# A change to a kernel

A Trainium2 kernel in raw Bass. Each change is traced through the code before it is run; then its result is given, and at the end why.

## The inputs

From the reference program:

~~~python
kernel_name = 'mk_adaln_ffn_d1_seqx_r2_a35757'
_drawn_inputs = setup_inputs
def setup_inputs(seed: int=0):
    np.random.seed(seed)
    _w = jnp.asarray
    def _rec_inputs():
        import jax
        import jax.numpy as jnp
        _rk = jax.random.key(seed)
        x = 0.5 + 0.2887 * jax.random.normal(jax.random.fold_in(_rk, 1), (8, 1024, 512), jnp.float32)
        _lenS = 1024 - jax.random.randint(jax.random.fold_in(_rk, 7), (8,), 0, max(1, 1024 // 4) + 1, jnp.int32)
        _lenS2 = 1024 - jax.random.randint(jax.random.fold_in(_rk, 8), (8,), 0, max(1, 1024 // 4) + 1, jnp.int32)
        condB_zX = jax.random.uniform(jax.random.fold_in(_rk, 11), (8,), jnp.float32, 0.0, 0.983423)
        condB_zY = jax.random.uniform(jax.random.fold_in(_rk, 12), (8,), jnp.float32, 0.0, 0.979075)
        condB_zR = jax.random.uniform(jax.random.fold_in(_rk, 13), (8,), jnp.float32, 0.0, 0.9968)
        return (x, condB_zX, condB_zY, condB_zR)
    x, condB_zX, condB_zY, condB_zR = _rec_inputs()
    def _L0_cond_setup():
        import jax, jax.numpy as jnp
        import numpy as np
        key = jax.random.key(seed)
        k1, k2, k3, k4 = jax.random.split(key, 4)
        B, H, W = (64, 512, 512)
        return {'y': jax.random.uniform(k1, (B, H, W), dtype=jnp.float32), 'zX': jax.random.uniform(k2, (B, 1), dtype=jnp.float32), 'zY': jax.random.uniform(k3, (B, 1), dtype=jnp.float32), 'zR': jax.random.uniform(k4, (B, 1), dtype=jnp.float32), 'dx': 1, 'dy': 1}
    _L0_cond_all = _L0_cond_setup()
    _L0_cond_in = {k: v for k, v in _L0_cond_all.items() if k in ()}
    del _L0_cond_all
    def _L0_ffn_setup():
        import jax, jax.numpy as jnp
        import numpy as np
        LORA_DIM = 16
        LORA_TOKEN_INDEX = 1
        B, S, D, H = (4, 1024, 512, 2048)
        key = jax.random.key(seed)
        ks = jax.random.split(key, 6)
        x = jax.random.normal(ks[0], (B, S, D), dtype=jnp.float32)
        W1 = jax.random.normal(ks[1], (H, D), dtype=jnp.float32) * 0.02
        b1 = jnp.zeros((H,), dtype=jnp.float32)
        W2 = jax.random.normal(ks[2], (D, H), dtype=jnp.float32) * 0.02
        b2 = jnp.zeros((D,), dtype=jnp.float32)
        scale = jnp.asarray(0.001, dtype=jnp.float32)
        return {'x': x, 'W1': W1, 'b1': b1, 'W2': W2, 'b2': b2, 'scale': scale}
    _L0_ffn_all = _L0_ffn_setup()
    _L0_ffn_in = {k: v for k, v in _L0_ffn_all.items() if k in ('W1', 'b1', 'W2', 'b2', 'scale')}
    del _L0_ffn_all
    return {'x': x, 'condB_zX': condB_zX, 'condB_zY': condB_zY, 'condB_zR': condB_zR, 'L0_ffn_W1': _L0_ffn_in['W1'], 'L0_ffn_b1': _L0_ffn_in['b1'], 'L0_ffn_W2': _L0_ffn_in['W2'], 'L0_ffn_b2': _L0_ffn_in['b2'], 'L0_ffn_scale': _L0_ffn_in['scale']}
def setup_inputs(seed=0):
    import zlib
    import numpy as np
    out = dict(_drawn_inputs(seed))
    spreads = {'L0_ffn_b1': (0.0, 0.1), 'L0_ffn_b2': (0.0, 0.1)}
    factors = {'condB_zR': 3.461}
    for name, (base, spread) in spreads.items():
        noise = np.random.default_rng([zlib.crc32(name.encode()), seed]).standard_normal(out[name].shape)
        drawn = base * np.exp(spread * noise) if base else spread * noise
        out[name] = jnp.asarray(drawn.astype(out[name].dtype))
    for name, factor in factors.items():
        out[name] = (out[name] * factor).astype(out[name].dtype)
    return out
~~~

## The kernel

This version passes the check below. Parts that the changes do not touch are left out, as marked.

~~~python
import concourse.bass as bass
from concourse import mybir
from contextlib import ExitStack
def adaln_ffn_kernel(nc: bass.Bass, xT, x, z, w1, b1, w2, b2, scale, out):
    f32 = mybir.dt.float32
    f32r = mybir.dt.float32r
    ALU = mybir.AluOpType
    ACT = mybir.ActivationFunctionType
    B, S, D = 8, 1024, 512
    NK, NI = 16, 8
    SP, DP = S + 2, D + 2
    EP = nc.dram_tensor("ep_scratch", (B * 8, D), f32, kind="Internal").ap()
# ... lines 13 to 15 left out
    with ctx:
        def sb(name, shape, dt=f32):
            return ctx.enter_context(nc.sbuf_tensor(name, shape, dt))
        def sem(name):
            return ctx.enter_context(nc.semaphore(name))
        yh0 = sb("yh0", [128, 5, 2, 512], f32r)
        yl0 = sb("yl0", [128, 5, 2, 512], f32r)
        yh1 = sb("yh1", [128, 2, 2, 512], f32r)
        yl1 = sb("yl1", [128, 2, 2, 512], f32r)
        W2h = sb("W2h", [128, NK, 512], f32r)
        W2l = sb("W2l", [128, NK, 512], f32r)
        gh = sb("gh", [128, 2, 512], f32r)
        gl = sb("gl", [128, 2, 512], f32r)
        W1h = sb("W1h", [128, 2, 5, 256], f32r)
        W1l = sb("W1l", [128, 2, 5, 256], f32r)
        y12 = [sb("y1", [128, 4, 512]), sb("y2", [128, 4, 512])]
        SS = sb("SS", [128, 2, 512])
        X = sb("X", [128, 6, 130])
        R1 = sb("R1", [128, 2, 4, 256])
        Ts = sb("Ts", [128, 4, 256])
        UVs = sb("UVs", [128, 4, 512])
        W2s = sb("W2s", [128, 2, 512])
        xr = sb("xr", [128, 4, 512])
        EB1 = sb("EB1", [128, 256])
        EB2 = sb("EB2", [128, 4, 128])
        XS = sb("XS", [128, 6, 18])
        SC = sb("SC", [128, 2, 4, 8])
        b1t = sb("b1t", [128, NK])
        scr = sb("scr", [128, 4, 8])
        wz = sb("wz", [128, 256], mybir.dt.bfloat16)
        junk = sb("junk", [128, 1])
        zt = sb("zt", [128, B, 3])
        zc = sb("zc", [128, 2, B])
        zn = sb("zn", [64, 6])
        po = [ctx.enter_context(nc.psum_tensor(f"po{t}", [128, 512], f32)) for t in range(4)]
        ph = [ctx.enter_context(nc.psum_tensor(f"ph{t}", [128, 512], f32)) for t in range(4)]
        y1, y2 = y12
        N = xr[0:64, 0:3, :]
        nW = xr[0:64, 3, :]
        nA = Ts[0:64, 0:2, :].rearrange("p a q -> p (a q)")
        nB = Ts[0:64, 2:4, :].rearrange("p a q -> p (a q)")
        class Mark:
            def __init__(self, sem_, value=None):
                self.sem, self.value = sem_, value
        class Engine:
            def __init__(self, name):
                self.sem, self.plan = sem(name), []
            def put(self, when, emit, *after):
                mark = Mark(self.sem)
                self.plan.append((when, len(self.plan), emit, after, mark))
                return mark
            def settle(self):
                self.plan.sort(key=lambda q: q[:2])
                n = 0
                for _, _, emit, _, mark in self.plan:
                    if mark.value is None:
                        n += 1
                        mark.value = n
            def run(self, e):
                seen = {}
                for _, _, emit, after, mark in self.plan:
                    for m in after:
                        if isinstance(m, tuple):
                            m = m[0][m[1]]
                        if m is not None and seen.get(m.sem.name, 0) < m.value:
                            e.wait_ge(m.sem, m.value)
                            seen[m.sem.name] = m.value
                    ins = emit(e)
                    if mark.sem is self.sem:
                        ins.then_inc(self.sem, 1)
        class Slot:
            def __init__(self, name):
                self.sem, self.count = sem(name), 0
            def dma(self, eng, when, pairs, *after, **kw):
                self.count += 16 * len(pairs)
                mark = Mark(self.sem, self.count)
                def emit(e):
                    for dst, src in pairs:
                        e.dma_start(dst, src, **kw).then_inc(self.sem, 16)
                eng.plan.append((when, len(eng.plan), emit, after, mark))
                return mark
# ... lines 97 to 103 stand in the diff
        d_us = [Slot("d_us"), Slot("d_vs")]
        d_uv = [Slot(f"d_uv{i}") for i in range(4)]
        d_w = [Slot(f"d_w{i}") for i in range(2)]
        d_xr, d_xa = Slot("d_xr"), Slot("d_xa")
# ... lines 108 to 114 stand in the diff
            return lambda t: bass.AP(t.tensor, d0, list(dims))
        class Marks(dict):
            def at(self, b, *rest):
                return (self, (b, *rest)) if 0 <= b < B else None
        loE, loL, l2E, l2L = Marks(), Marks(), Marks(), Marks()
        hiE, hiL = Marks(), Marks()
        p1, p2, p6, p5, p3, p7, p4 = Marks(), Marks(), Marks(), Marks(), Marks(), Marks(), Marks()
        c11, c22, c21, cpP, cpU, cpV = Marks(), Marks(), Marks(), Marks(), Marks(), Marks()
        stU, stV, ldU, ldV = Marks(), Marks(), Marks(), Marks()
        loB, loT, loQ, tops, stT, ldQ, outer = Marks(), Marks(), Marks(), Marks(), Marks(), Marks(), Marks()
# ... lines 125 to 131 stand in the diff
        k_z = d_z.dma(sp, us(1.0), [(zt[:, :, :].rearrange("p b i -> p (b i)"),
                                     bass.AP(z.tensor, 0, [[0, 128], [1, 24]]))])
        k_N = d_N.dma(sp, us(0.0), [(N, bass.AP(x.tensor, 0, [[S * D, 8], [2 * D, 8], [D, 3], [1, D]]))])
        k_zn = d_zn.dma(sp, us(1.1), [(zn[:, 0:3], bass.AP(z.tensor, 0, [[3, 8], [0, 8], [1, 3]])),
                                      (zn[:, 5:6], bass.AP(scale.tensor, 0, [[0, 64], [1, 1]]))])
# ... lines 137 to 149 stand in the diff
        m_na = pool.put(us(6.0), lambda e: e.tensor_tensor(nA, N[:, 0, :], N[:, 2, :], ALU.add), k_N)
        dve.put(us(6.0), lambda e: e.tensor_tensor(nB[:, 1:511], N[:, 1, 0:510], N[:, 1, 2:512], ALU.add), k_N)
        dve.put(us(6.1), lambda e: e.tensor_scalar(nB[:, 0:1], N[:, 1, 1:2], 2.0, None, ALU.mult))
        m = dve.put(us(6.2), lambda e: e.tensor_scalar(nB[:, 511:512], N[:, 1, 510:511], 2.0, None, ALU.mult))
        m2 = dve.put(us(6.3), lambda e: e.tensor_tensor(nW, nW, N[:, 1, :], ALU.mult), m_nw)
        m = dve.put(us(6.4), lambda e: e.scalar_tensor_tensor(nW, nB, zn[:, 0:1], nW, ALU.mult, ALU.add), m2)
        m = dve.put(us(6.5), lambda e: e.scalar_tensor_tensor(nW, nA, zn[:, 1:2], nW, ALU.mult, ALU.add), m, m_na)
# ... lines 157 to 165 stand in the diff
            o, tb = SC[:, b % 2, :, :], scr[:, :, :]
            a = dve.put(when, lambda e: e.tensor_scalar(o, cen, zc[:, 0, b:b + 1], zc[:, 1, b:b + 1],
                                                        ALU.mult, ALU.add), k, m_zc,
                        w2fold.at(b - 2, 15), outer.at(b - 2, 7))
            c = dve.put(when + .1, lambda e: e.tensor_tensor(tb, XS[:, 0:4, 2:17:2], XS[:, 2:6, 2:17:2], ALU.add))
            a = dve.put(when + .2, lambda e: e.tensor_tensor(o, o, cen, ALU.mult), a)
            a = dve.put(when + .3, lambda e: e.scalar_tensor_tensor(o, tb, zt[:, b, 0:1], o, ALU.mult, ALU.add), a)
            c = dve.put(when + .4, lambda e: e.tensor_tensor(tb, XS[:, 1:5, 1:16:2], XS[:, 1:5, 3:18:2], ALU.add), a)
# ... lines 174 to 180 stand in the diff
            four = lambda a: a.rearrange("p (c s) -> p c s", c=4)
            if b:
                T = t0(b - 1, 0, 0) + 30 + 51 * n
                s, pair = 0, SS
                w = [T + a for a in (-4, 19, 29, 37, 43, 47, 51)]
                free_y = [addS.at(b - 1, "S4"), opd.at(b - 1, 1), opd.at(b - 1, 4)] if h == 0 \
# ... lines 187 to 202 stand in the diff
                                                                       ALU.add))
            a = act.put(w[3], lambda e: e.activation(y_, x_[:, 1:5, 1:129], ACT.Identity, bias=zc[:, 1, b:b + 1],
                                                     scale=zc[:, 0, b:b + 1]), kx, m_zc, *free_y)
            ymul[b, n] = a = dve.put(w[4], lambda e: e.tensor_tensor(y_, y_, x_[:, 1:5, 1:129], ALU.mult), a)
            a = dve.put(w[5], lambda e: e.scalar_tensor_tensor(y_, sd, zt[:, b, 0:1], y_, ALU.mult, ALU.add), a, md)
            ytile[b, n] = dve.put(w[6], lambda e: e.scalar_tensor_tensor(y_, st, zt[:, b, 1:2], y_,
# ... lines 209 to 258 stand in the diff
            past = (b, i - 1) if i else (b - 1, 7)
            m = pool.put(w[3], lambda e: e.tensor_tensor(
                Ts[:, 0:4:2, :], R1[:, f, 0:1, :].broadcast_to([128, 2, 256]), R1[:, f, 1:3, :], ALU.subtract),
                k, stT.at(*past), loT.at(*past), m_ep)
            m = pool.put(w[4], lambda e: e.tensor_tensor(Ts[:, 1, :], Ts[:, 0, :], R1[:, f, 2, :], ALU.subtract), m)
            tops[b, i] = m = pool.put(w[5], lambda e: e.tensor_tensor(Ts[:, 3, :], Ts[:, 1, :], R1[:, f, 3, :],
                                                                        ALU.add), m)
            stT[b, i] = d_ts.dma(sp, w[6], [(TD[i].rearrange("p (a q) -> p a q", a=2), Ts[:, 2:4, :])], m,
                                 ldQ.at(b - 1, i))
            free = p3.at(b, i - 2) if i > 1 else p4.at(b - 1, 0 if i == 0 else 7)
            a = act.put(w[7], lambda e: e.activation(W1h[:, f, 0:3, :], R1[:, f, 1:4, :], ACT.Copy), k, free)
            loB[b, i] = dve.put(w[8], lambda e: e.tensor_tensor(
                W1l[:, f, 0:3, :], R1[:, f, 1:4, :], W1h[:, f, 0:3, :].bitcast(f32), ALU.subtract), a)
            a = act.put(w[9], lambda e: e.activation(W1h[:, f, 3:5, :], Ts[:, 0:2, :], ACT.Copy), m, free)
            loT[b, i] = dve.put(w[10], lambda e: e.tensor_tensor(
                W1l[:, f, 3:5, :], Ts[:, 0:2, :], W1h[:, f, 3:5, :].bitcast(f32), ALU.subtract), a)
        def blk1(i):
            return (0, 0) if i == 0 else (1, 0 if i % 2 else 2)
        def w1_second(b, i):
            T, s = t0(b, 1, i), i % 2
            f, o = blk1(i)
            stage = R1[:, 1, 2 * s:2 * s + 2, :]
            free = [loB.at(b, 7), loT.at(b, 7)] if i < 2 else [loQ.at(b, i - 2)]
            k = ldQ[b, i] = d_t[s].dma(sp, T - 62, [(stage, TD[i].rearrange("p (a q) -> p a q", a=2))], stT.at(b, i), *free)
            a = act.put(T - 34, lambda e: e.activation(W1h[:, f, o:o + 2, :], stage, ACT.Copy), k,
                        p3.at(b, 6) if i == 0 else p3.at(b, 7) if i < 3 else p4.at(b, i - 2))
            loQ[b, i] = dve.put(T - 29, lambda e: e.tensor_tensor(
                W1l[:, f, o:o + 2, :], stage, W1h[:, f, o:o + 2, :].bitcast(f32), ALU.subtract), a)
        def w2_when(b, n):
            return t0(b - 1, 1, 0) + 180 + 35 * n if b else 54 * (n // 2) + (6 if n % 2 == 0 else 34)
        k_e2 = {}
        def w2_tile(b, n):
            k, when, s = n ^ 1, w2_when(b, n), n % 2
# ... lines 292 to 303 stand in the diff
                    W2s[:, s, 128 * a:128 * a + 128], ALU.mult, ALU.add), kd, k_e2[b, jk], scal.at(b))
            w2fold[b, n] = m
            done = l2E if k % 2 == 0 else l2L
            m = act.put(when + 13, lambda e: e.activation(W2h[:, k, :], W2s[:, s, :], ACT.Copy), m,
                        done.at(b - 1, 1, k // 2))
            w2lo[b, n] = dve.put(when + 19, lambda e: e.tensor_tensor(
                W2l[:, k, :], W2s[:, s, :], W2h[:, k, :].bitcast(f32), ALU.subtract), m)
        def product(when, bank, f, blk, yh, yl, s, first, *after):
            def emit(e):
                for c in range(2):
                    wc = slice(128 * c, 128 * c + 128)
                    e.matmul(bank[:, :], W1h[:, f, blk, wc], yh[:, s, c, :], start=first and c == 0, stop=False,
                             skip_group_check=not first)
                    e.matmul(bank[:, :], W1h[:, f, blk, wc], yl[:, s, c, :], start=False, stop=False,
                             skip_group_check=not first)
                    mm = e.matmul(bank[:, :], W1l[:, f, blk, wc], yh[:, s, c, :], start=False, stop=c == 1,
                                  skip_group_check=not first)
                return mm
            return pe.put(when, emit, *after)
        def layer2(when, b, h, i, late, tt):
            k = 2 * i + (1 if late == h else 0)
            k = 2 * i + 1 if (late, h) in ((0, 0), (1, 1)) else 2 * i
            def emit(e):
                for t in tt:
                    st = slice(128 * t, 128 * t + 128)
                    first, last = i == 0 and late == 0, i == NI - 1 and late == 1
                    e.matmul(po[t][:, :], gh[:, late, st], W2h[:, k, :], start=first, stop=False)
                    e.matmul(po[t][:, :], gh[:, late, st], W2l[:, k, :], start=False, stop=False)
                    mm = e.matmul(po[t][:, :], gl[:, late, st], W2h[:, k, :], start=False, stop=last)
                return mm
            after = [(loL if late else loE).at(b, h, i), w2lo.at(b, k ^ 1)]
            if i == 0 and late == 0:
                bb, hh = (b, 0) if h else (b - 1, 1)
                after += [ev.at(bb, hh, t) for t in tt]
            return pe.put(when, emit, *after)
        def gelu(b, h, i, late, bank, when, *after):
            k = 2 * i + 1 if (late, h) in ((0, 0), (1, 1)) else 2 * i
            m = act.put(when[0], lambda e: e.activation(bank[:, :], bank[:, :], ACT.Gelu, bias=b1t[:, k:k + 1]),
                        k_b1, *after)
            past = (b, h, i - 1) if i else (b, 0, 7) if h else (b - 1, 1, 7)
            a = act.put(when[1], lambda e: e.activation(gh[:, late, :], bank[:, :], ACT.Copy), m,
                        (l2L if late else l2E).at(*past))
            (loL if late else loE)[b, h, i] = dve.put(when[2], lambda e: e.tensor_tensor(
                gl[:, late, :], bank[:, :], gh[:, late, :].bitcast(f32), ALU.subtract), a)
        def half0(b, i):
            T, f = t0(b, 0, i), i % 2
            X, Y = ph[f], ph[2 + f]
            g = (b - 1, 1, i + 4)
            fx = [loE.at(b, 0, i - 2), loL.at(b, 0, i - 2)] if i > 1 else \
                [loL.at(b - 1, 1, 4 + i), loE.at(b - 1, 1, 6 + i)]
            fy = [loE.at(b, 0, i - 2)] if i > 1 else [loL.at(b - 1, 1, 6 + i), loE.at(b - 1, 1, 4 + i)]
# ... lines 355 to 373 stand in the diff
            gelu(b, 0, i, 1, X, (T + 55, T + 58, T + 64), p3.at(b, i))
        def half1(b, i):
            T = t0(b, 1, i)
            su, sv = ((1, 0), (2, 3))[i % 2]
            Z, Q = ph[i % 4], ph[(i + 2) % 4]
            f, o = blk1(i)
            free = c21.at(b, i - 2) if i > 1 else (stU.at(b, 7), stV.at(b, 7))[i]
            ldU[b, i] = d_uv[su].dma(sp, T - (26 if i else 14), [(UVs[:, su, :], UV[i, 0])], stU.at(b, i), free)
            free = c22.at(b, i - 2) if i > 1 else (c11.at(b, 7), c22.at(b - 1, 7))[i]
            ldV[b, i] = d_uv[sv].dma(sp, T - 30, [(UVs[:, sv, :], UV[i, 1])], stV.at(b, i), free)
            fz = [loE.at(b, 0, i + 4), loL.at(b, 0, i + 6)] if i < 2 else [loE.at(b, 0, i + 4), loE.at(b, 1, i - 2)] if i < 4 \
                else [loL.at(b, 1, i - 4), loE.at(b, 1, i - 2)]
            m = p7[b, i] = product(T, Z, f, o, yh1, yl1, 0, True, loQ.at(b, i), opd.at(b, 5), *fz)
            c22[b, i] = dve.put(T + 6, lambda e: e.tensor_tensor(Q[:, :], Z[:, :], UVs[:, sv, :], ALU.add),
                                m, ldV.at(b, i), loE.at(b, 0, i + 6) if i < 2 else loL.at(b, 1, i - 2))
            m = p4[b, i] = product(T + 18, Z, f, o + 1, yh1, yl1, 1, False, loQ.at(b, i), opd.at(b, 6), c22.at(b, i))
            c21[b, i] = dve.put(T + 24, lambda e: e.tensor_tensor(Z[:, :], Z[:, :], UVs[:, su, :], ALU.add),
                                m, ldU.at(b, i))
            gelu(b, 1, i, 0, Q, (T + 11, T + 18.5, T + 23), c22.at(b, i))
            gelu(b, 1, i, 1, Z, (T + 29, T + 36.5, T + 41), c21.at(b, i))
        def l2_of(b, h, i, T, h_next):
            spots = (12, 21, 24, 27) if h_next == 0 else (6, 9, 12, 15)
            for t in range(4):
                l2E[b, h, i] = layer2(T + spots[t], b, h, i, 0, [t])
            w = T + (36 if h_next == 0 else 24)
            if i < NI - 1:
                l2L[b, h, i] = layer2(w, b, h, i, 1, [0, 1, 2, 3])
            else:
                for t in range(4):
                    l2L[b, h, i] = m = layer2(w + 3 * t, b, h, i, 1, [t])
                    ev[b, h, t] = dve.put(w + 3 * t + 3, lambda e, t=t: e.tensor_tensor(
                        xr[:, t, :], po[t][:, :], xr[:, t, :], ALU.add), m, ldX.at(b, h))
                    stO[b, h, t] = d_o[t].dma(sp, w + 3 * t + 6, [(
                        out[b, 512 * h + 128 * t:512 * h + 128 * t + 128, :], xr[:, t, :])], ev.at(b, h, t))
        def load_x(b, h):
            when = t0(b, 1, 5) if h else t0(b, 0, 2)
            bb, hh = (b, 0) if h else (b - 1, 1)
            k = d_xr.dma(sp, when, [(xr[:, :, :], bass.AP(x.tensor, (b * S + 512 * h) * D,
                                                         [[D, 128], [128 * D, 4], [1, D]]))],
                         k_ep, *[stO.at(bb, hh, t) for t in range(4)],
                         addS.at(b, "S2") if h == 0 else addS.at(b + 1, "S2"),
# ... lines 415 to 425 stand in the diff
            past = (b - 1, 1, 7)
            load_x(b, 0)
            for i in range(NI):
                w1_pair(b, i)
                for n in range(2 * i, 2 * i + 2):
                    w2_tile(b, n)
                half0(b, i)
                if past[0] >= 0:
                    l2_of(*past, t0(b, 0, i), 0)
                past = (b, 0, i)
            if b + 1 < B:
                scalars(b + 1, t0(b, 1, 0) - 20)
                for n in range(8):
                    stencil(b + 1, n)
            for i in range(NI):
                w1_second(b, i)
            if b + 1 < B:
                operands(b + 1)
            load_x(b, 1)
            for i in range(NI):
                half1(b, i)
                l2_of(*past, t0(b, 1, i), 1)
                past = (b, 1, i)
        l2_of(*past, t0(B, 0, 0), 1)
        for q in (pe, act, dve, pool, sp):
            q.settle()
        block = ctx.enter_context(nc.Block())
        @block.sync
        def _(e):
            sp.run(e)
            for t in range(4):
                e.wait_ge(d_o[t].sem, d_o[t].count)
        @block.gpsimd
        def _(e):
            pool.run(e)
        @block.tensor
        def _(e):
            pe.run(e)
        @block.scalar
        def _(e):
            act.run(e)
        @block.vector
        def _(e):
            dve.run(e)
_INS = ["xT", "x", "z", "w1", "b1", "w2", "b2", "scale"]
def kernel(x, condB_zX, condB_zY, condB_zR, L0_ffn_W1, L0_ffn_b1, L0_ffn_W2, L0_ffn_b2, L0_ffn_scale):
    import numpy as _np
    import concourse.bacc as _bacc
    from concourse import mybir as _mybir
    from concourse.bass_utils import run_bass_kernel_spmd as _run
    x = _np.asarray(x)
    w1 = _np.asarray(L0_ffn_W1).reshape(4, 128, 4, 128, 4).transpose(0, 2, 3, 4, 1).reshape(8, 2, 128, 2, 2, 128)
    w1 = w1.transpose(0, 2, 3, 1, 4, 5).reshape(8, 128, 1024)
    w2 = _np.asarray(L0_ffn_W2).reshape(512, 4, 128, 4).transpose(1, 3, 2, 0).reshape(16, 128, 512)
    xT = _np.pad(x.transpose(0, 2, 1), ((0, 0), (1, 1), (1, 1)), mode="reflect")
    data = {
        "xT": xT, "x": x, "z": _np.stack([condB_zX, condB_zY, condB_zR], axis=1),
        "w1": w1, "b1": L0_ffn_b1, "w2": w2, "b2": L0_ffn_b2, "scale": _np.asarray(L0_ffn_scale).reshape(1),
    }
    nc = _bacc.Bacc("TRN2", target_bir_lowering=False, num_devices=1)
    arrays, args = {}, []
    for name in _INS:
        a = _np.ascontiguousarray(data[name])
        arrays[f"in_{name}_dram"] = a
        args.append(nc.dram_tensor(f"in_{name}_dram", a.shape, _mybir.dt.from_np(a.dtype), kind="ExternalInput").ap())
    args.append(nc.dram_tensor("out_0_dram", (8, 1024, 512), _mybir.dt.float32, kind="ExternalOutput").ap())
    adaln_ffn_kernel(nc, *args)
    r = _run(nc, [arrays], core_ids=[0])
    return r.results[0]["out_0_dram"]
~~~

## The check

Each version is built for the chip and then run in the instruction-level simulator with its race detector on. The run must end, and the outputs must be finite and agree with the reference within bounds. A version can fail by a data race, a semaphore race, a deadlock, NaN or inf, wrong values, a read of memory that it has not written, or a refusal by the build. The simulator fills memory that was never written with NaN and refuses most reads of bytes that still belong to an earlier tile.

## Change 1, to the kernel above

~~~diff
--- before.py
+++ after.py
@@ -97,7 +97,7 @@
         pe, act, dve, pool, sp = [Engine(n) for n in ("s_pe", "s_act", "s_dve", "s_pool", "s_sp")]
         d_z, d_zn, d_N, d_b1, d_ep = [Slot(n) for n in ("d_z", "d_zn", "d_N", "d_b1", "d_ep")]
         d_xs, d_e1, d_e2 = Slot("d_xs"), Slot("d_e1"), Slot("d_e2")
-        d_x = [Slot(f"d_x{i}") for i in range(4)]
+        d_x = [Slot(f"d_x{i}") for i in range(5)]
         d_r = [Slot(f"d_r{i}") for i in range(2)]
         d_t = [Slot(f"d_t{i}") for i in range(2)]
         d_ts = Slot("d_ts")
@@ -108,7 +108,7 @@
         d_o = [Slot(f"d_o{t}") for t in range(4)]
         U = 0.2267
         def us(a):
-            return (a - 40) / U
+            return (a - 36) / U
         def t0(b, h, i):
             return 720 * b + (432 + 36 * i if h else 54 * i)
         def sub(d0, *dims):
@@ -125,7 +125,7 @@
         w2lo, w2hi, w2fold = Marks(), Marks(), Marks()
         ev, stO, ldX = Marks(), Marks(), Marks()
         ytile = Marks()
-        ymul, yadd = Marks(), Marks()
+        ymul, yadd, sten = Marks(), Marks(), Marks()
         opd = Marks()
         addS = Marks()
         scal = Marks()
@@ -137,13 +137,19 @@
         k_b1 = d_b1.dma(sp, us(9.0), [(b1t[:, :].rearrange("p (j c) -> p j c", j=4),
                                        b1.rearrange("(j p c) -> p j c", j=4, c=4))])
         m_wz = pool.put(us(0.0), lambda e: e.memset(wz[:, :], 0.0))
+        m = pool.put(us(0.1), lambda e: e.memset(EB2[0:64, 2, :], 0.0))
+        m_sel = pool.put(us(0.2), lambda e: e.memset(EB2[0:1, 2, :], 1.0), m)
+        for a in range(2):
+            m_dg = pool.put(us(5 + a), lambda e, a=a: e.affine_select(
+                EB2[:, a, :], zt[:, 0, a:a + 1].broadcast_to([128, 128]), [[-1, 128]], ALU.is_equal, 0.0,
+                base=0, channel_multiplier=1), k_z)
         act.put(us(2.0), lambda e: e.activation(junk[:, :], zt[:, 0, 0:1], ACT.Gelu), k_z)
         def coefficients(when, zz, first):
             a = dve.put(when, lambda e: e.tensor_scalar(zz[3], zz[2], -1.0, None, ALU.mult), first)
             a = dve.put(when + 0.1, lambda e: e.tensor_tensor(zz[4], zz[0], zz[1], ALU.add))
             a = dve.put(when + 0.2, lambda e: e.tensor_scalar(zz[4], zz[4], -2.0, None, ALU.mult), a)
             return dve.put(when + 0.3, lambda e: e.tensor_tensor(zz[4], zz[4], zz[2], ALU.add), a)
-        m_zn = coefficients(us(5.0), [zn[:, i:i + 1] for i in range(5)], k_zn)
+        m_zn = coefficients(us(5.4), [zn[:, i:i + 1] for i in range(5)], k_zn)
         m_zc = coefficients(us(5.2), [zt[:, :, 0], zt[:, :, 1], zt[:, :, 2], zc[:, 0, :], zc[:, 1, :]], k_z)
         m_nw = act.put(us(6.0), lambda e: e.activation(nW, N[:, 1, :], ACT.Identity, bias=zn[:, 4:5],
                                                        scale=zn[:, 3:4]), k_N, m_zn)
@@ -157,9 +163,9 @@
         m_ep = dve.put(us(6.6), lambda e: e.tensor_scalar(
             N[:, 0, :].rearrange("p (c q) -> p c q", c=4), nW.rearrange("p (q c) -> p c q", c=4),
             zn[:, 5:6], None, ALU.mult), m)
-        k_ep = d_ep.dma(sp, us(11.0), [(EP[:, :], N[:, 0, :])], m_ep)
+        k_ep = d_ep.dma(sp, us(13.0), [(EP[:, :], N[:, 0, :])], m_ep)
         def scalars(b, when):
-            k = d_xs.dma(sp, when - 80 if b else us(2.5),
+            k = d_xs.dma(sp, when - 80 if b else us(1.3),
                          [(XS[:, :, :], bass.AP(xT.tensor, b * DP * SP + 1, [[4 * SP, 128], [SP, 6], [1, 18]]))],
                          scal.at(b - 1))
             cen = XS[:, 1:5, 2:17:2]
@@ -174,7 +180,23 @@
             scal[b,] = dve.put(when + .5, lambda e: e.scalar_tensor_tensor(o, tb, zt[:, b, 1:2], o,
                                                                           ALU.mult, ALU.add), c)
         halo = lambda a: a.rearrange("p a q -> p (a q)")[:, 0:780].rearrange("p (r s) -> p r s", r=6)
-        Xs = [X[:, :, :], halo(UVs[:, 0:2, :]), halo(UVs[:, 2:4, :]), halo(R1[:, 1, :, :])]
+        Xs = [X[:, :, :], halo(UVs[:, 0:2, :]), halo(UVs[:, 2:4, :]), halo(R1[:, 1, :, :]), halo(SS[:, :, :])]
+        def stencil_pe(n, s, y_, w, free_x):
+            x_, bank = Xs[s], (po[0], po[1], po[2], None, po[3], ph[1], ph[3])[n]
+            kx = d_x[s].dma(act if n < 4 else sp, w[0], [(x_, bass.AP(
+                xT.tensor, 128 * n, [[4 * SP, 128], [SP, 6], [1, 130]]))], *free_x)
+            def emit(e):
+                near = [x_[:, 0:4, 1:129], x_[:, 2:6, 1:129], x_[:, 1:5, 0:128], x_[:, 1:5, 2:130]]
+                for a, src in enumerate(near):
+                    mm = e.matmul(bank[:, :].rearrange("p (c s) -> p c s", c=4), EB2[:, a // 2, :], src,
+                                  start=a == 0, stop=a == 3)
+                return mm
+            sten[0, n] = pe.put(w[7], emit, kx, m_dg)
+            a = act.put(w[3], lambda e: e.activation(y_, x_[:, 1:5, 1:129], ACT.Identity, bias=zc[:, 1, 0:1],
+                                                     scale=zc[:, 0, 0:1]), kx, m_zc)
+            ymul[0, n] = a = dve.put(w[4], lambda e: e.tensor_tensor(y_, y_, x_[:, 1:5, 1:129], ALU.mult), a)
+            ytile[0, n] = dve.put(w[5], lambda e: e.tensor_tensor(
+                y_, bank[:, :].rearrange("p (c s) -> p c s", c=4), y_, ALU.add), a, sten.at(0, n))
         def stencil(b, n):
             h, q = divmod(n, 4)
             y_ = y12[h][:, :, 128 * q:128 * q + 128]
@@ -187,16 +209,21 @@
                     else [opd.at(b - 1, 5), opd.at(b - 1, 6)]
                 past = (b, n - 1) if n else (b - 1, 7)
                 prev = ytile.at(*past)
-                free_x = [ymul.at(*past), yadd.at(*past), ymul.at(0, 4), yadd.at(0, 4)]
+                free_x = [ymul.at(*past), yadd.at(*past), ymul.at(0, 4), sten.at(0, 4)]
             else:
-                s, pair = n % 4, SS if n % 2 == 0 else W2s
-                T = us(10 + 2.4 * n)
-                w = [us(1.2 + 0.5 * n) if n < 4 else T - 24, us(6.5 + 2.7 * n), us(7.9 + 2.7 * n), T - 5, T, T + 4, T + 8]
+                s, pair = (0, 1, 2, 3, 0, 1, 2, 4)[n], W2s
+                on_pe = n % 4 != 3
+                T = us((14.5, 17, 20.5, 18.5, 24, 27.5, 31, 29)[n])
+                w = [us((0.3, 0.5, 0.7, 0.9, 14.8, 18.4, 22, 1.1)[n]), us(9 if n == 3 else 20), us(10.5 if n == 3 else 21.5),
+                     us((8, 9, 10, 11.5, 19.5, 23.5, 27, 13)[n]), T, T + 3, T + 7, us(10 + 3.5 * (n - n // 4))]
                 free_y = []
-                prev = ytile.at(0, n - 2) if n > 1 else None
-                free_x = [ymul.at(0, n - 4), yadd.at(0, n - 4)] if n > 3 else []
+                prev = ytile.at(0, 3) if n == 7 else None
+                free_x = [ymul.at(0, n - 4), sten.at(0, n - 4)] if 3 < n < 7 else []
+                if b == 0 and on_pe:
+                    stencil_pe(n, s, y_, w, free_x)
+                    return
             x_, st, sd = Xs[s], four(pair[:, 0, :]), four(pair[:, 1, :])
-            kx = d_x[s].dma(sp, w[0], [(x_, bass.AP(xT.tensor, b * DP * SP + 128 * n,
+            kx = d_x[s].dma(act if b == 0 and n < 4 else sp, w[0], [(x_, bass.AP(xT.tensor, b * DP * SP + 128 * n,
                                                     [[4 * SP, 128], [SP, 6], [1, 130]]))], *free_x)
             md = pool.put(w[1], lambda e: e.tensor_tensor(sd, x_[:, 0:4, 1:129], x_[:, 2:6, 1:129], ALU.add), kx, prev)
             yadd[b, n] = mt = pool.put(w[2], lambda e: e.tensor_tensor(st, x_[:, 1:5, 0:128], x_[:, 1:5, 2:130],
@@ -209,50 +236,64 @@
                                                                          ALU.mult, ALU.add), a, mt)
         A11, A12, A21, A22 = y1[:, 0:2, :], y1[:, 2:4, :], y2[:, 0:2, :], y2[:, 2:4, :]
         S1 = xr[:, 0:2, :]
-        def parts(b, when, slot, src, free, *after):
+        def parts(b, when, slot, src, free, *after, cut=slice(0, 512)):
             yh, yl, s = (yh0, yl0, slot) if slot < 5 else (yh1, yl1, slot - 5)
-            a = act.put(when, lambda e: e.activation(yh[:, s, :, :], src, ACT.Copy), free, *after)
+            a = act.put(when, lambda e: e.activation(yh[:, s, :, cut], src[:, :, cut], ACT.Copy), free, *after)
             opd[b, slot] = dve.put(when + 5, lambda e: e.tensor_tensor(
-                yl[:, s, :, :], src, yh[:, s, :, :].bitcast(f32), ALU.subtract), a)
+                yl[:, s, :, cut], src[:, :, cut], yh[:, s, :, cut].bitcast(f32), ALU.subtract), a)
         def operands(b):
             T = t0(b - 1, 1, 0)
             w = [T + a for a in (-30, 4, 56, 76, 82, 104, 110, 140, 146)] if b else \
-                [us(a) for a in (22, 25, 34, 35.2, 36, 36.4, 37.5, 37.6, 39.5)]
-            lo, hi = ytile.at(b, 3), ytile.at(b, 7)
-            parts(b, w[0], 0, A11, p1.at(b - 1, 7), lo)
-            parts(b, w[1], 1, A12, p2.at(b - 1, 7), lo)
-            m1 = dve.put(w[2], lambda e: e.tensor_tensor(S1, A21, A22, ALU.add), hi, m_ep if b == 0 else None,
-                         k_ep if b == 0 else None, *[stO.at(b - 1, 0, t) for t in range(2)])
-            m3 = dve.put(w[3], lambda e: e.tensor_tensor(A21, A21, A11, ALU.subtract), hi, m1)
-            parts(b, w[4], 2, S1, p5.at(b - 1, 7), m1)
-            m2 = dve.put(w[5], lambda e: e.tensor_tensor(A11, A11, S1, ALU.subtract), opd.at(b, 0), m3)
-            parts(b, w[6], 3, A11, p6.at(b - 1, 7), m2)
-            addS[b, "S4"] = m4 = dve.put(w[7], lambda e: e.tensor_tensor(A12, A12, A11, ALU.add), opd.at(b, 1), m2)
+                [us(a) for a in (22, 23.2, 27, 28, 28.4, 28.8, 29.3, 29.6, 30)]
+            parts(b, w[0], 0, A11, p1.at(b - 1, 7), ytile.at(b, 3), ytile.at(b, 2))
+            parts(b, w[1], 1, A12, p2.at(b - 1, 7), ytile.at(b, 3), ytile.at(b, 2))
+            for q in range(1 if b else 2):
+                cut = slice(0, 512) if b else slice(256 * q, 256 * q + 256)
+                late = us(31.6) - us(27) if q else 0
+                hi = [ytile.at(b, 7), ytile.at(b, 6)] if b or q else [ytile.at(b, 4), ytile.at(b, 5)]
+                m1 = dve.put(w[2] + late, lambda e: e.tensor_tensor(S1[:, :, cut], A21[:, :, cut], A22[:, :, cut], ALU.add),
+                             *hi, *([m_ep, k_ep] if b == 0 else []), *[stO.at(b - 1, 0, t) for t in range(2)])
+                m3 = dve.put(w[3] + late, lambda e: e.tensor_tensor(A21[:, :, cut], A21[:, :, cut], A11[:, :, cut],
+                                                                    ALU.subtract), m1, ytile.at(b, 3), ytile.at(b, 2))
+                parts(b, w[4] + late, 2, S1, p5.at(b - 1, 7), m1, cut=cut)
+                m2 = dve.put(w[5] + late, lambda e: e.tensor_tensor(A11[:, :, cut], A11[:, :, cut], S1[:, :, cut],
+                                                                    ALU.subtract), opd.at(b, 0), m3)
+                parts(b, w[6] + late, 3, A11, p6.at(b - 1, 7), m2, cut=cut)
+                m4 = dve.put(w[7] + late, lambda e: e.tensor_tensor(A12[:, :, cut], A12[:, :, cut], A11[:, :, cut],
+                                                                    ALU.add), opd.at(b, 1), m2)
+                parts(b, w[8] + late, 4, A12, p3.at(b - 1, 7), m4, cut=cut)
             addS[b, "S2"] = m2
             addS[b, "S3"] = m3
-            parts(b, w[8], 4, A12, p3.at(b - 1, 7), m4)
+            addS[b, "S4"] = m4
         def operands2(b):
             T = t0(b, 0, 0)
             parts(b, T + 20 if b else T + 20, 5, A21, p7.at(b - 1, 7), addS.at(b, "S3"))
             parts(b, T + 38 if b else T + 38, 6, A22, p4.at(b - 1, 7), ytile.at(b, 7))
         def w1_pair(b, i):
             T, f, j = t0(b, 0, i), i % 2, i // 2
-            ahead = (-134, -90, -80) if b == 0 and i == 1 else (-134, -110, -100) if i == 1 else \
+            ahead = (-134, -110, -100) if i == 1 else \
                 (-150, -118, -108) if i == 2 else (-162, -120, -110)
             w = [T + a for a in (*ahead, -50, -43, -39, -30, -45, -36, -29.5, -21)] if b or i else \
-                [us(a) for a in (14, 18, 20, 25, 26.5, 27.5, 29, 24.6, 25.5, 28.2, 29)]
+                [us(a) for a in (13.5, 14, 15.8, 22, 23.4, 24.2, 25, 22, 23.5, 25, 26)]
             back = outer.at(b, i - 1) if i else outer.at(b - 1, 7)
-            k = d_e1.dma(sp, w[0], [(EB1[:, :], EP[8 * b + j:8 * b + j + 1,
-                         256 * (i % 2):256 * (i % 2) + 256].broadcast_to([128, 256]))], k_ep, back)
+            if b or i:
+                k = d_e1.dma(sp, w[0], [(EB1[:, :], EP[8 * b + j:8 * b + j + 1,
+                             256 * (i % 2):256 * (i % 2) + 256].broadcast_to([128, 256]))], k_ep,
+                             None if (b, i) == (0, 1) else back)
+                even = EB1[:, :]
+            else:
+                k = pe.put(w[0], lambda e: e.matmul(ph[2][:, 0:256], EB2[0:64, 2, :], N[:, 0, 0:256],
+                                                    start=True, stop=True), m_ep, m_sel)
+                even = ph[2][:, 0:256]
             free = [loT.at(b, i - 2), tops.at(b, i - 2)] if i > 1 else \
                 [tops.at(b - 1, 6), loT.at(b - 1, 6)] if i == 0 else [loQ.at(b - 1, 6), loQ.at(b - 1, 7)]
             free += [loB.at(b, i - 2)] if i > 1 else [loB.at(b - 1, 6)] if i == 0 else []
             if b == 0 and i < 2:
-                free += [] if i == 0 else [ymul.at(0, 7), yadd.at(0, 7)]
+                free += [] if i == 0 else [ymul.at(0, 3), yadd.at(0, 3)]
             for cd in range(4):
                 h, c = divmod(cd, 2)
                 m = act.put(w[1] + 1.7 * cd, lambda e, h=h, c=c, cd=cd: e.activation(
-                    R1[:, f, 2 * h:2 * h + 2, 128 * c:128 * c + 128], EB1[:, :].rearrange("p (a q) -> p a q", a=2),
+                    R1[:, f, 2 * h:2 * h + 2, 128 * c:128 * c + 128], even.rearrange("p (a q) -> p a q", a=2),
                     ACT.Copy, scale=SC[:, b % 2, cd, j:j + 1]), k, scal.at(b), *free)
             outer[b, i] = m
             k = d_r[f].dma(pool, w[2], [(R1[:, f, :, :].rearrange("p a q -> p (a q)"), w1[i])], m, accum_op=ALU.add)
@@ -292,12 +333,12 @@
             jk, ck = divmod(k, 4)
             past = (b, n - 1) if n else (b - 1, 15)
             if n % 4 == 0:
-                k_e2[b, jk] = d_e2.dma(sp, when - 26 if b or n else us(13), [(
+                k_e2[b, jk] = d_e2.dma(sp, when - 26 if b or n else us(31.2), [(
                     EB2[:, :, :], bass.AP(EP.tensor, (8 * b + 4) * D + jk * 128, [[0, 128], [D, 4], [1, 128]]))],
-                    k_ep, w2fold.at(*past))
+                    k_ep, w2fold.at(*past), *([sten.at(0, 6), outer.at(0, 0)] if b == 0 and n == 0 else []))
             past2 = (b, n - 2) if n > 1 else (b - 1, 14 + n)
-            kd = d_w[s].dma(sp, when - 30 if b or n else us(31), [(W2s[:, s, :], w2[k])], w2lo.at(*past2),
-                            ytile.at(0, 7) if b == 0 and n < 2 else None)
+            kd = d_w[s].dma(sp, when - 30 if b or n else us(31.3), [(W2s[:, s, :], w2[k])], w2lo.at(*past2),
+                            *([ytile.at(0, 7), ytile.at(0, 6)] if b == 0 and n < 2 else []))
             for a in range(4):
                 m = dve.put(when + 1.5 * a, lambda e, a=a: e.scalar_tensor_tensor(
                     W2s[:, s, 128 * a:128 * a + 128], EB2[:, a, :], SC[:, b % 2, ck, 4 + a:5 + a],
@@ -355,19 +396,19 @@
             m = p1[b, i] = product(T, X, f, 0, yh0, yl0, 0, True, loB.at(b, i), opd.at(b, 0), *fx)
             cpP[b, i] = act.put(T + 6, lambda e: e.activation(UVs[:, 0, :], X[:, :], ACT.Copy), m,
                                 c11.at(b, i - 1) if i else c22.at(b - 1, 6),
-                                ytile.at(0, 7) if b == 0 else None)
+                                *([ytile.at(0, 5), ytile.at(0, 6)] if b == 0 else []))
             m = p2[b, i] = product(T + 6, Y, f, 2, yh0, yl0, 1, True, loB.at(b, i), opd.at(b, 1), *fy)
             c11[b, i] = dve.put(T + 12, lambda e: e.tensor_tensor(Y[:, :], Y[:, :], UVs[:, 0, :], ALU.add),
                                 m, cpP.at(b, i))
             m = p6[b, i] = product(T + 15, X, f, 4, yh0, yl0, 3, False, loT.at(b, i), opd.at(b, 3), cpP.at(b, i))
             cpU[b, i] = act.put(T + 21, lambda e: e.activation(UVs[:, 1, :], X[:, :], ACT.Copy), m,
                                 stU.at(b, i - 1) if i else c21.at(b - 1, 6),
-                                ytile.at(0, 7) if b == 0 else None)
+                                *([ytile.at(0, 5), ytile.at(0, 6)] if b == 0 else []))
             stU[b, i] = d_us[0].dma(sp, T + 24, [(UV[i, 0], UVs[:, 1, :])], cpU.at(b, i), ldU.at(b - 1, i))
             m = p5[b, i] = product(T + 30, X, f, 3, yh0, yl0, 2, False, loT.at(b, i), opd.at(b, 2), cpU.at(b, i))
             cpV[b, i] = act.put(T + 36, lambda e: e.activation(UVs[:, 2, :], X[:, :], ACT.Copy), m,
                                 stV.at(b, i - 1) if i else c21.at(b - 1, 7),
-                                ytile.at(0, 4) if b == 0 else None)
+                                ytile.at(0, 6) if b == 0 else None)
             stV[b, i] = d_us[1].dma(sp, T + 39, [(UV[i, 1], UVs[:, 2, :])], cpV.at(b, i), ldV.at(b - 1, i))
             m = p3[b, i] = product(T + 48, X, f, 1, yh0, yl0, 4, False, loB.at(b, i), opd.at(b, 4), cpV.at(b, i))
             gelu(b, 0, i, 0, Y, (T + 23, T + 30.5, T + 37), c11.at(b, i))
@@ -415,11 +456,11 @@
                          opd.at(b, 2) if h == 0 else opd.at(b + 1, 2))
             ldX[b, h] = d_xa.dma(pool, when + 62, [(xr[:, :, :], bass.AP(b2.tensor, 0, [[0, 128], [0, 4], [1, D]]))],
                                  k, accum_op=ALU.add)
-        scalars(0, us(9))
+        scalars(0, us(13))
         for n in range(8):
             stencil(0, n)
-        pe.put(us(21), lambda e: [e.matmul(ph[3][:, 0:256], wz[:, 0:128], wz[:, :], start=True, stop=True)
-                                  for _ in range(20)][-1], m_wz, ytile.at(0, 2))
+        pe.put(us(3), lambda e: [e.matmul(ph[0][:, 0:256], wz[:, 0:128], wz[:, :], start=True, stop=True)
+                                 for _ in range(36)][-1], m_wz)
         operands(0)
         for b in range(B):
             operands2(b)
~~~

### Trace

1. Diff, in order.
   - `d_x` grows to 5 slots.
   - `us(a)` becomes `(a - 36) / U`.
   - `sten` is added to the Marks.
   - Pool writes a selector in `EB2[0:64, 2, :]` and two diagonals in `EB2[:, 0:2, :]`. `m_zn` moves to us(5.4).
   - `k_ep` moves to us(13), the first XS load to us(1.3).
   - `Xs` gains a halo over SS. `stencil_pe` uses banks po0, po1, po2, po3, ph1 and ph3.
   - `stencil` gets new times, slots and waits for b=0, and sends n = 0, 1, 2, 4, 5, 6 to `stencil_pe`.
   - `parts` gains `cut`. `operands` runs two column halves for b=0.
   - `w1_pair(0, 0)` takes its row from a matmul into ph2.
   - `k_e2`, `kd`, `cpP`, `cpU` and `cpV` change waits. `scalars(0)` moves to us(13). The warm-up goes to ph0 with 36 matmuls.

2. Diagonals. `affine_select` compares partition minus column with 0, so `EB2[:, 0, :]` becomes diag(zX of batch 0) and `EB2[:, 1, :]` diag(zY). In `stencil_pe`, `a // 2` gives 0, 0, 1, 1 over `near`, which pairs row neighbours (x_[:,0:4], x_[:,2:6]) with zX and column neighbours with zY. That matches the `sd` and `st` terms of the old path. Output is 4 x 128 = 512 fp32, one bank. Both operands are fp32 in SBUF, and TensorE writes PSUM. The matmul waits `kx, m_dg`, and `m_dg` is the second select, a later count than either memset. The values and the readiness hold.

3. Selector. `memset(EB2[0:64, 2, :], 0.0)` is followed by `memset(EB2[0:1, 2, :], 1.0)` waiting on `m`. The matmul with `N[:, 0, 0:256]` yields row 0 of EP in all 128 partitions, as the b=0, i=0 DMA did (j=0, columns 0:256). It waits `m_ep, m_sel`. ScalarE reads ph2 after `k`. Correct in content.

4. Is `xr[0:64, 0, 0:256]` overwritten by S1 before that matmul has read it? S1's write names `hi`, with `ytile[0, 4]`, whose DVE instruction waits on `sten.at(0, 4)` at us(20.5). The selector matmul is at us(13.5) on the same PE queue, and the Trainium skill states that matmuls complete in program order. That wait covers it.

5. Reused inputs. n=4 reloads X after `ymul.at(0, 0), sten.at(0, 0)`; the ScalarE read is upstream of `ymul`. n=5 and n=6 do likewise. n=7 uses the SS halo on `d_x[4]`, fresh. n=3 uses R1[:, 1], and `w1_pair(0, 1)` waits `ymul.at(0, 3), yadd.at(0, 3)`. The W2s pair of n=3 is reused by n=7 after `ytile.at(0, 3)`. `k_e2[0, 0]` waits `sten.at(0, 6)` and `outer.at(0, 0)` before replacing the diagonals and selector.

6. PSUM banks. ph1 and ph3 are read by DVE in `ytile[0, 5]` and `ytile[0, 6]`; the later products into them wait on DVE marks such as `loB.at(0, 1)`. ph2 is next written by `p2[0, 0]` after `loB.at(0, 0)`, downstream of the `outer` reads through the R1 DMA. The warm-up's ph0 is rewritten only by the same PE.

7. Queue order on DVE. `settle` sorts by `when`, and `run` emits `e.wait_ge(m.sem, m.value)` before each instruction, own-engine marks included. So a DVE entry may only name DVE marks with a smaller `when`. Computing the b=0 times, one us being 1/0.2267 = 4.411 units:
   - `ytile[0, n]` on the PE path is at `w[5]` = T + 3; n=3 and n=7 are at `w[6]` = T + 7.
   - n=0: 15.18 us; n=1: 17.68; n=2: 21.18; n=3: 20.09.
   - n=4: 24.68; n=5: 27.5 + 0.68 = 28.18; n=6: 31.68; n=7: 30.59.

8. `parts` 0 and 1: ScalarE entries at us(22) and us(23.2) wait `ytile[0, 3]` and `ytile[0, 2]`; their DVE subtractions sit at us(23.13) and us(24.33). Those marks lie earlier, so both are met.

9. Is `m1` for q=0 placed after what it waits on? It is put at `w[2] + late`, with `w[2]` = us(27) = (27 - 36)/0.2267 = -39.70 and late = 0. For b=0, q=0, `hi` is `[ytile.at(b, 4), ytile.at(b, 5)]`. `ytile[0, 5]` has T = us(27.5) = -37.49 and `w[5]` = -34.49. `m1` is therefore earlier in the DVE plan than `ytile[0, 5]`.

10. Could `seen` suppress the wait? `seen` holds only values already waited for. Every DVE mark is numbered in sorted order, so `ytile[0, 5]` carries a number above that of `m1`. Previous entries cannot have waited for it and gone on. The code thus emits a wait on `s_dve` for a count only reached by an instruction behind the wait on the same queue. No other engine increments `s_dve`: `then_inc(self.sem, 1)` uses each engine's own semaphore. Nothing can release it.

11. The second half has the same shape. `late` = 4.6/0.2267 = 20.29, so `m1` for q=1 is at -19.41. `ytile[0, 6]` is at us(31) + 3 = -22.06 + 3 = -19.06, again later, and `hi` names it. `ytile[0, 7]` at us(29) + 7 = -23.88 is in time. The version before had `m1` at us(34) against a last ytile near 28.6 us of the same scale, so this wait on a later entry arises with the new times.

12. Remaining places. `kd` for n < 2 waits `ytile` 7 and 6, which only become late because DVE stops. `cpP` and `cpU` wait `ytile` 5 and 6 and write UVs[:, 0] and UVs[:, 1], the halo of n=5; `cpV` waits `ytile` 6 for the halo of n=6. These are ScalarE waits at positive times and are consistent in themselves.

13. Weighing. The memory accesses checked are ordered by their marks. The DVE self-wait in `m1` is unconditional in the plan and independent of timing: DVE stops before `ymul[0, 5]` and `ytile[0, 5]`, after which ScalarE, PE and the stores starve. The forecast is a deadlock in the prologue of batch 0.

Verdict before the run: it deadlocks (chance of passing: 3 in 100).

### Result

The version deadlocked.

~~~text
DeadlockException: Deadlock detected!
simulate(): machine quiescent with 17 timeline(s) still parked — deadlock:
  core 0 I-12177: parked on SemWait { wait: SyncWait { sync_type: semaphore, id: 102, ant_name: Some("s_dve"), wait_mode: sem_ge_imm, wait_value: Some(40), wait_reg: None }, receive_overhead_ns: 11 }
  core 0 I-1846: parked on SemWait { wait: SyncWait { sync_type: semaphore, id: 101, ant_name: Some("s_act"), wait_mode: sem_ge_imm, wait_value: Some(32), wait_reg: None }, receive_overhead_ns: 8 }
  core 0 I-2804: parked on SemWait { wait: SyncWait { sync_type: semaphore, id: 102, ant_name: Some("s_dve"), wait_mode: sem_ge_imm, wait_value: Some(56), wait_reg: None }, receive_overhead_ns: 12 }
  core 0 I-79: parked on SemWait { wait: SyncWait { sync_type: semaphore, id: 102, ant_name: Some("s_dve"), wait_mode: sem_ge_imm, wait_value: Some(47), wait_reg: None }, receive_overhead_ns: 0 }
  core 0 I-9229: parked on SemWait { wait: SyncWait { sync_type: semaphore, id: 102, ant_name: Some("s_dve"), wait_mode: sem_ge_imm, wait_value: Some(37), wait_reg: None }, receive_overhead_ns: 8 }
[cut]
~~~

## Trying a fix

Steps 9 to 11 found it. Recounted in `settle` order, the wait for `s_dve` 40 names `ytile[0, 5]`, while `m1` for q=0 is count 37, the value another line awaits. The times of both halves must move behind the tiles they name.

~~~diff
--- before.py
+++ after.py
@@ -245,5 +245,5 @@
             T = t0(b - 1, 1, 0)
             w = [T + a for a in (-30, 4, 56, 76, 82, 104, 110, 140, 146)] if b else \
-                [us(a) for a in (22, 23.2, 27, 28, 28.4, 28.8, 29.3, 29.6, 30)]
+                [us(a) for a in (22, 23.2, 28.3, 29.3, 29.7, 30.1, 30.6, 30.9, 31.3)]
             parts(b, w[0], 0, A11, p1.at(b - 1, 7), ytile.at(b, 3), ytile.at(b, 2))
             parts(b, w[1], 1, A12, p2.at(b - 1, 7), ytile.at(b, 3), ytile.at(b, 2))
~~~

`m1` for q=0 moves to us(28.3), after `ytile[0, 5]` at us(28.18); q=1 moves to us(32.9), after `ytile[0, 6]` at us(31.68). `late` is unchanged and the chain keeps its order. The last subtraction lands near unit 4.5, before `w2_tile` at 6, and every product waits for its operand marks. The remaining risk is a race in a reused buffer or bank that the deadlock hid; the printed waits appear to cover these. Chance of passing: 86 in 100.

The patched version failed with a data race.

~~~text
RaceCondition: Single-core race (core 0)
READ(y2) without proper synchronization with prior op WRITE(y2) which is Activation instruction #26, but this READ is only synchronized with Activation instructions through #25.
Prior Instruction I-9227 : ACT Activation wait:S[d_x2]>=32 out=[dt.float32@y2_set+256:[[2048, 128], [512, 4], [1, 128]]] in=[dt.float32@UVs_set+1155:[[2048, 128], [130, 4], [1, 128]], dt.float32@zc_set+8:[[16, 128], [1, 1]], dt.float32@zc_set:[[16, 128], [1, 1]], 0] func=ActivationFunctionType.Identity  update:S[s_act]++1
Current Instruction I-12181 : DVE TensorTensor wait:S[d_ep]>=16 out=[dt.float32@xr_set+256:[[2048, 128], [512, 2], [1, 256]]] in=[dt.float32@y2_set+256:[[2048, 128], [512, 2], [1, 256]], dt.float32@y2_set+1280:[[2048, 128], [512, 2], [1, 256]]] op=AluOpType.add  update:S[s_dve]++1
~~~

### A second try, on top of the first

The deadlock is gone, and a second fault that it hid now shows. The read `I-12181` is `m1` with `y2_set+256`, 256 columns wide, so columns 256:512, yet it still emits the `d_ep` wait that `seen` drops after its first use; it is thus the q=0 entry. The change put the loop over `q` around lambdas that look up `cut` only when `run` calls them, when it holds the last slice. So `m1` for q=0 reads the columns of n=6, whose ScalarE write `I-9227` is #26, before `ymul[0, 6]` waits for it. `m3`, `m2` and `m4` have the same slip, and would also apply their updates twice to the second half and never to the first. Each lambda must bind its own `cut`; `parts` already gets it as a parameter.

~~~diff
--- before.py
+++ after.py
@@ -252,13 +252,13 @@
                 late = us(31.6) - us(27) if q else 0
                 hi = [ytile.at(b, 7), ytile.at(b, 6)] if b or q else [ytile.at(b, 4), ytile.at(b, 5)]
-                m1 = dve.put(w[2] + late, lambda e: e.tensor_tensor(S1[:, :, cut], A21[:, :, cut], A22[:, :, cut], ALU.add),
+                m1 = dve.put(w[2] + late, lambda e, cut=cut: e.tensor_tensor(S1[:, :, cut], A21[:, :, cut], A22[:, :, cut], ALU.add),
                              *hi, *([m_ep, k_ep] if b == 0 else []), *[stO.at(b - 1, 0, t) for t in range(2)])
-                m3 = dve.put(w[3] + late, lambda e: e.tensor_tensor(A21[:, :, cut], A21[:, :, cut], A11[:, :, cut],
+                m3 = dve.put(w[3] + late, lambda e, cut=cut: e.tensor_tensor(A21[:, :, cut], A21[:, :, cut], A11[:, :, cut],
                                                                     ALU.subtract), m1, ytile.at(b, 3), ytile.at(b, 2))
                 parts(b, w[4] + late, 2, S1, p5.at(b - 1, 7), m1, cut=cut)
-                m2 = dve.put(w[5] + late, lambda e: e.tensor_tensor(A11[:, :, cut], A11[:, :, cut], S1[:, :, cut],
+                m2 = dve.put(w[5] + late, lambda e, cut=cut: e.tensor_tensor(A11[:, :, cut], A11[:, :, cut], S1[:, :, cut],
                                                                     ALU.subtract), opd.at(b, 0), m3)
                 parts(b, w[6] + late, 3, A11, p6.at(b - 1, 7), m2, cut=cut)
-                m4 = dve.put(w[7] + late, lambda e: e.tensor_tensor(A12[:, :, cut], A12[:, :, cut], A11[:, :, cut],
+                m4 = dve.put(w[7] + late, lambda e, cut=cut: e.tensor_tensor(A12[:, :, cut], A12[:, :, cut], A11[:, :, cut],
                                                                     ALU.add), opd.at(b, 1), m2)
                 parts(b, w[8] + late, 4, A12, p3.at(b - 1, 7), m4, cut=cut)
~~~

Each half now works on its own columns: q=0 reads what `ytile` 4 and 5 finished, and q=1 what `ytile` 6 and 7 finished. The default argument changes no count, time or space, and `emit(e)` still passes one value. Batches above 0 have a single slice and keep their meaning. A further hidden race in the prologue or in left-out lines remains possible, but the printed waits on the reused halos and banks hold on recounting. Chance of passing: 88 in 100.

The patched version passed the check.

The last run confirms both repairs together. The patched version was not run on a chip, and the bindings in `m3`, `m2` and `m4` were not run apart from the one in `m1`. The patch cures both faults and keeps the two column halves. It moves the chain from `m1` on 1.3 us later in the plan. The first try's "reused buffer or bank" was wrong: the hidden race was in `y2`, through `cut`.

## Why change 1 failed

The code's own rule decides the deadlock: `self.plan.sort(key=lambda q: q[:2])` numbers the Vector marks in time order, so an entry cannot wait for a Vector mark that sorts later. Before the change `m1` stood well behind the last `ytile`.

A second rule decides the race. A lambda looks up a loop variable when it is called, and `run` calls `emit(e)` only after the whole plan is built. The old `operands` had no loop and used whole tiles, so its lambdas had nothing to rebind.

A chip would hang on the self-wait too: the count can only come from an instruction behind the wait, and the Trainium skill's PSUM page calls the Vector queue strict FIFO.

The trace in hindsight. The trace's forecast was right. Steps 9 and 10 decided it. Step 11's second self-wait is also real (`m1` 50, `ytile[0, 6]` 51); it was never reached in a run, and the patched version removes it.

Step 6 is false in "rewritten only by the same PE": `gelu` writes `bank[:, :]` of ph0 from ScalarE, and `c22` and `c21` write it from VectorE. The next write is still PE's.

The trace missed the second fault, which the first try's run exposed once the deadlock was gone. Step 1's "two column halves" held only for `parts`, which takes `cut` as an argument, until the patched version bound `cut=cut` in the four lambdas. No verdict step rested on left-out lines.

To carry over. When a change retimes entries in a plan sorted by time, compare each wait on the engine's own semaphore with the sort position of the mark it names. When it wraps deferred lambdas in a loop, check that each loop value is bound at creation.
